# A change to a kernel

A Trainium2 kernel in raw Bass. Each change is traced through the code before it is run; then its result is given, and at the end why.

## The inputs

From the reference program:

~~~python
kernel_name = 'mk_prb_d2_jaxref_r8_3bb18f'
~~~

The reference program's inputs, by name, type and shape:

~~~text
L0_attn_x: float32 [8, 512, 128]
L0_attn_ddlerp_w: float32 [128, 128]
L0_attn_mix_r: float32 [128]
L0_attn_mix_k: float32 [128]
L0_attn_mix_v: float32 [128]
L0_attn_mix_g: float32 [128]
L0_attn_mix_w: float32 [128]
L0_attn_r_w: float32 [128, 128]
L0_attn_k_w: float32 [128, 128]
L0_attn_v_w: float32 [128, 128]
L0_attn_g_w: float32 [128, 128]
L0_attn_w_w: float32 [128, 128]
L0_attn_out_w: float32 [128, 128]
L0_attn_gn_weight: float32 [128]
L0_attn_gn_bias: float32 [128]
L0_ffn_w_qr: float32 [4, 128]
L0_ffn_w_kvr: float32 [4, 128]
L0_ffn_w_q: float32 [4, 512, 128]
L0_ffn_w_kv: float32 [4, 1024, 128]
L0_ffn_w_out: float32 [4, 128, 512]
L0_ffn_null_kv: float32 [2, 4, 8, 1, 64]
L0_ffn_null_token: float32 [1, 1, 128]
L1_attn_W_in: float32 [128, 136]
L1_attn_b_in: float32 [136]
L1_attn_W_g: float32 [136, 8]
L1_attn_b_g: float32 [8]
L1_attn_W_out: float32 [136, 128]
L1_attn_b_out: float32 [128]
L1_ffn_Wq: float32 [128, 2560]
L1_ffn_Wkv: float32 [128, 5120]
L1_ffn_Ws: float32 [128, 40]
L1_ffn_Wd: float32 [128, 40]
L1_ffn_Wo: float32 [64, 640]
~~~

## The kernel

This version passes the check below. Parts that the changes do not touch are left out, as marked.

~~~python
from contextlib import ExitStack
import concourse.bass as bass
from concourse import mybir
F32 = mybir.dt.float32
I32 = mybir.dt.int32
ALU = mybir.AluOpType
ACT = mybir.ActivationFunctionType
X = mybir.AxisListType.X
P = 128
B, T, D = 8, 512, 128
NT = T // P
LN_EPS = 1e-5
AH, ADH = 16, 8
GN_EPS = 0.00064
NPAIR = 4
G, NQ, NK = 4, 128, 64
H, DH = 8, 64
HP = H // 2
# ... lines 19 to 24 stand in the diff
QUERY, KEY, VALUE = range(KINDS)
CW = H * DH
SCALE = DH ** -0.5
NCHUNK = NT * KINDS * E
# ... lines 29 to 36 stand in the diff
T_LAG, M_LAG = D_LAG + 1, D_LAG + 2
A_LAG, Z_LAG, F_LAG = D_LAG + 5, D_LAG + 6, D_LAG + 8
N_LOADS = 18
class Banks:
    def __init__(self, banks, filled, freed, units):
        self.banks, self.filled_sem, self.freed = banks, filled, freed
# ... lines 43 to 45 left out
    def bank(self, name):
        return self.banks[self.where[self.at[name]]]
    def filled(self, name):
        return self.filled_sem, self.at[name] + 1
# ... lines 50 to 54 left out
        before = [m for m in range(n) if self.where[m] == self.where[n]]
# ... lines 56 to 58 left out
    def was_read(self, name):
        return self._read(self.at[name])
def chunk_kind(c):
    return c // (KINDS * E), (KEY, QUERY, VALUE)[c // E % KINDS], c % E
def l0_slots():
    early = [(-0.1, ("dd",)), (0.9, ("tanh",)), (1.9, ("lerp",)), (4.1, ("vr",)), (4.6, ("vre",))]
    a = [[("lerp2",)], [("kw",)], [("kwe",)], [("g",)], [("ge",), ("selq", 0)], [("selq", 1)], [("gq",)], [("gqe",)],
# ... lines 66 to 69 left out
    a += [[("se", G - 1)], [("soft", 0)], [("soft", 1)], [("shift", 0)], [("shift", 1)], [("exp",)], [("sums", 0)],
          [("sums", 1)], [("norm",)], [], [("ptn",)], [("ptne",), ("pt", 0)], [("pte", 0), ("vw", 0)]]
    for g in range(G):
        a.append([("vwe", g)])
        a.append([("o", g)] + ([("pt", g + 1)] if g + 1 < G else []))
# ... lines 75 to 89 stand in the diff
    def add(cost, *stage):
        nonlocal now
        out.append((now, stage))
        now += cost
    add(1.0, "xT")
    add(1.0, "xTe")
    add(2.5, "gates")
    for d in range(1, E):
        add(0.7, "rank", d)
    add(2.5, "sig")
    def att(a):
        for t in range(NT):
            if a == H * t + Z_LAG + 1:
                add(0.0, "ze", t)
        add(1.8, "att", a)
        for t in range(NT):
            if a == H * t + T_LAG:
                add(0.5, "turn", t)
        for t in range(NT):
            if a == H * t + Z_LAG:
                add(0.5, "z", t)
            if a == H * t + F_LAG:
                add(0.5, "fin", t)
    for n in range(NCHUNK + S_LAG):
        add(1.0, "chunk", n)
        if n == 4:
            add(0.5, "state")
        if n >= NCHUNK - 2:
            att(n - NCHUNK + 2)
# ... lines 119 to 124 stand in the diff
    with ctx:
        def sb(name, shape, dt=F32):
            return ctx.enter_context(nc.sbuf_tensor(name, shape, dt))
# ... lines 128 to 138 left out
        ddw_s = sb("ddw_s", [P, D])
        mix_s = sb("mix_s", [P, 5])
        projw_s = sb("projw_s", [P, 5, D])
# ... lines 142 to 147 left out
        M_s = sb("M_s", [P, G, 2, HP, P])
        u9_s = sb("u9_s", [P, G, H + 1])
# ... lines 150 to 157 stand in the diff
        bsi_s = sb("bsi_s", [SD, 1])
        bgt_s = sb("bgt_s", [SD, 1])
# ... lines 160 to 163 left out
        dif = sb("dif", [P, T])
        th = sb("th", [P, T])
        aa = sb("aa", [P, T])
        lp = sb("lp", [P, 2, T])
# ... lines 168 to 199 left out
        xn2 = sb("xn2", [P, NT, D])
        x2T = sb("x2T", [P, T])
        zg = sb("zg", [P, NT * 2 * H * E])
        sg = sb("sg", [P, NT * 2 * H * E])
        wins = sb("wins", [P, NT * 2 * H * E])
        yg = sb("yg", [P, E * CW])
# ... lines 206 to 212 stand in the diff
        nmax = sb("nmax", [P, NATT])
        den = sb("den", [P, NATT])
        rden = sb("rden", [P, NATT])
        st9 = sb("st9", [SD + 1, T])
# ... lines 217 to 222 left out
        bank = [ctx.enter_context(nc.psum_tensor(f"bank{k}", [P, 512], F32)) for k in range(8)]
# ... lines 224 to 227 left out
        def ssem(name):
            s = sem(name)
            step_sems.append(s)
            return s
        p_ld = ssem("p_ld"); p_ldx = [ssem(f"p_ldx{k}") for k in range(2)]; p_ldw = ssem("p_ldw"); p_cst = ssem("p_cst")
        p_bn = ssem("p_bn"); p_nt = ssem("p_nt"); p_xn = ssem("p_xn"); p_wr = ssem("p_wr")
        p_fill = ssem("p_fill"); p_act = ssem("p_act"); p_dve = ssem("p_dve")
        p_top = ssem("p_top"); p_pos = ssem("p_pos"); p_posT = ssem("p_posT"); p_zero = ssem("p_zero")
        p_blk = ssem("p_blk"); p_log = ssem("p_log"); p_st = [ssem(f"p_st{s}") for s in range(2)]; p_misc = ssem("p_misc")
        p_ld2 = ssem("p_ld2")
        ld_x = ssem("ld_x"); ld_xn = ssem("ld_xn"); x1_free = ssem("x1_free"); next_xT = ssem("next_xT")
        ld_posT = ssem("ld_posT"); ld_pos = ssem("ld_pos")
        dif_ready = ssem("dif_ready"); th_done = ssem("th_done"); e_done = ssem("e_done")
        af_ready = ssem("af_ready"); lerp_ready = ssem("lerp_ready")
        r_fill = ssem("r_fill"); r_act = ssem("r_act"); r_dve = ssem("r_dve")
        yT_fill = ssem("yT_fill"); yT_read = ssem("yT_read"); att_fill = ssem("att_fill")
        vr_sent = ssem("vr_sent"); tg_done = ssem("tg_done"); dec_ready = ssem("dec_ready")
        vb_in = [ssem(f"vb_in{s}") for s in range(2)]
        rb_in = [ssem(f"rb_in{s}") for s in range(2)]
        kv_done = ssem("kv_done"); scan_done = ssem("scan_done"); prod_done = ssem("prod_done")
        ot_done = ssem("ot_done")
        sel_ready = ssem("sel_ready"); selT_ready = ssem("selT_ready")
        smt_done = ssem("smt_done"); sig_ready = ssem("sig_ready")
        soft = ssem("soft"); e0_done = ssem("e0_done"); p0_ready = ssem("p0_ready")
        gn = ssem("gn"); sq_done = ssem("sq_done"); gnp = ssem("gnp"); y_ready = ssem("y_ready")
        cnt_s = ssem("cnt_s"); base_s = ssem("base_s"); x0_new = ssem("x0_new"); x1_new = ssem("x1_new")
        x1_copied = ssem("x1_copied"); ln_s = ssem("ln_s")
        t_fill = ssem("t_fill"); t_act = ssem("t_act"); t_dve = ssem("t_dve")
# ... lines 256 to 262 stand in the diff
        zm_ready = ssem("zm_ready"); zt_done = ssem("zt_done")
        lo_sem, hi_sem = step_sems[0].num, step_sems[-1].num
        assert [s.num for s in step_sems] == list(range(lo_sem, hi_sem + 1)), [s.num for s in step_sems]
        p_units = [(f"xT{b}", "act") for b in range(B)]
# ... lines 267 to 270 left out
        r_units = [("dd", "act"), ("v", "act"), ("r", "act"), ("k", "act"), ("w", "act"), ("g", "dve"),
# ... lines 272 to 275 left out
        for g in range(G):
            r_units += [(f"pt{g}", "act"), (f"vw{g}", "dve"), (f"o{g}", "act")]
# ... lines 278 to 284 stand in the diff
            if s[0] == "chunk" and k < NCHUNK:
                y_units.append((f"y{k}", "dve", k % 3 if k + 1 < NCHUNK else 0))
            if s[0] == "chunk" and 0 <= k - Q_LAG < NCHUNK and chunk_kind(k - Q_LAG)[1:] == (QUERY, E - 1):
                t_units.append((f"q{chunk_kind(k - Q_LAG)[0]}", "act", 0))
            if s[0] == "chunk" and 0 <= k - K_LAG < NCHUNK and chunk_kind(k - K_LAG)[1:] == (KEY, E - 1):
                t_units.append((f"k{chunk_kind(k - K_LAG)[0]}", "act", 1))
            if s[0] == "att" and k < NATT:
                y_units.append((f"s{k}", "act", k % 2 if k > 0 else 2))
            if s[0] == "att" and 0 <= k - PT_LAG < NATT:
                t_units.append((f"pt{k - PT_LAG}", "act"))
            if s[0] == "turn":
# ... lines 296 to 300 left out
        TB = Banks(bank[2:4], t_fill, {"act": t_act, "dve": t_dve, "si": si_read}, t_units)
# ... lines 302 to 381 left out
        first = [(when, ("l0",) + s) for when, s in l0_slots()]
        second = [(when, ("l1",) + s) for when, s in l1_slots()]
        L0 = [s for _, s in first]
        L1 = [s for _, s in second]
        BODY = [s for _, s in sorted(first + second, key=lambda u: u[0])]
        @block.sync
        def _(sp):
# ... lines 389 to 392 left out
                             x[b].rearrange("(t p) d -> p t d", p=P)).then_inc(p_ldx[b * 2 // B], 16)
            loads = [(stage["wq"], wqn), (stage["wk"], wkn), (stage["wv"], wvn), (stage["wo"], won),
# ... lines 395 to 401 stand in the diff
            for dst, src in loads:
                sp.dma_start(dst, src, allow_slow_non_contiguous=True).then_inc(p_ld, 16)
            assert len(loads) == N_LOADS
            for b in range(B):
# ... lines 406 to 408 left out
                sp.wait_ge(p_act, PB.was_read(f"xT{b}")[1])
# ... lines 410 to 424 left out
            sp.wait_ge(p_ld2, 16 * len(loads2))
# ... lines 426 to 431 left out
            def stages_of(l0_b, l1_b):
# ... lines 433 to 444 left out
                def l0_kwe():
                    sp.wait_ge(af_ready, 2)
                    sp.wait_ge(dif_ready, 1)
                    sp.wait_ge(*RB.filled("dd"))
                    sp.dma_start(xTp[:, 1:T + 1], xT_d[bass.ds(l0_b + 1, 1)].rearrange("a p t -> (a p) t")).then_inc(next_xT, 16)
                def pair(dst, src, q, s):
# ... lines 451 to 453 left out
                def l0_vre():
                    sp.wait_ge(*RB.was_read("v"))
                    sp.dma_start(v_d, vf).then_inc(vr_sent, 16)
                    sp.wait_ge(*RB.was_read("r"))
# ... lines 458 to 467 left out
                def l1_store():
                    sp.wait_ge(*TB.was_read(f"f{NT - 1}"))
# ... lines 470 to 476 left out
            load, st, _ = stages_of(0, None)
# ... lines 478 to 482 left out
            with sp.Fori(0, B - 1) as i:
                load, st, store = stages_of(i + 1, i)
# ... lines 485 to 489 left out
            _, st, store = stages_of(None, B - 1)
# ... lines 491 to 494 left out
        def _(gp):
            gp.memset(ident[:, :], 0.0).then_inc(p_cst, 1)
            gp.wait_ge(p_cst, 1)
            gp.affine_select(out=ident[:, :], in_=ident[:, :], compare_op=ALU.not_equal, fill=1.0, base=0,
                             pattern=[[-1, P]], channel_multiplier=1).then_inc(p_cst, 1)
            gp.iota(iota1[:, :], [[1, P]], base=1, channel_multiplier=0,
                    allow_small_or_imprecise_dtypes=True).then_inc(p_cst, 1)
            gp.iota(iotac[:, :], [[1, 1]], base=1, channel_multiplier=1,
                    allow_small_or_imprecise_dtypes=True).then_inc(p_cst, 1)
            gp.iota(rank0[:, :], [[1, E]], base=0, channel_multiplier=0,
                    allow_small_or_imprecise_dtypes=True).then_inc(p_cst, 1)
# ... lines 506 to 515 stand in the diff
                gp.wait_ge(vb_in[q % 2], 16 * (q // 2 + 1))
                gp.tensor_tensor(vb[:, q % 2, :, :], vb[:, q % 2, :, :],
                                 kf[:, :].unsqueeze(1).broadcast_to((P, 2, T)), ALU.mult).then_inc(kv_done, 1)
            def l0_prod(q):
# ... lines 520 to 522 left out
            def l0_norm():
# ... lines 524 to 527 left out
            def l0_gnsq():
                gp.wait_ge(gn, 2)
                gp.tensor_tensor(lp[:, 0, :], th[:, :], th[:, :], ALU.mult).then_inc(sq_done, 1)
            def l0_gn3():
# ... lines 532 to 537 left out
                gp.wait_ge(*RB.was_read("g"))
# ... lines 539 to 551 left out
            def l1_chunk(n):
# ... lines 553 to 556 left out
                if kind != QUERY and e > 0:
                    gp.wait_ge(y_dve, YB.was_read(f"y{c}")[1])
# ... lines 559 to 562 left out
            def l1_att(a):
                t, r = divmod(a - M_LAG, H)
                if r == 0 and 0 <= t < NT:
                    gp.wait_ge(*TB.was_read(f"o{t}"))
                    if t > 0:
                        gp.wait_ge(*TB.filled(f"z{t - 1}"))
# ... lines 569 to 575 stand in the diff
            step_over(gp, 2)
            with gp.Fori(0, B - 1) as i:
                run(st, BODY)
                step_over(gp, i + 3)
            run(st, L1)
        @block.scalar
        def _(act):
            act.preload_act_table_set("exp_and_others")
            for b in range(B):
                act.wait_ge(*PB.filled(f"xT{b}"))
# ... lines 586 to 588 left out
                act.activation(xt_ev[:, b % 2, :], PB.bank(f"xT{b}")[:, :], ACT.Copy).then_inc(p_act, 1)
            for k in range(4 * G):
                act.wait_ge(*PB.filled(f"fold{k}"))
                g, which = k // 4, k % 4
                dst, scale = (A_s, SCALE) if which < 2 else (M_s, 1.0)
                act.activation(dst[:, g, which % 2, :, :].rearrange("p a b -> p (a b)"), PB.bank(f"fold{k}")[:, :],
                               ACT.Copy, scale=scale).then_inc(p_act, 1)
            act.wait_ge(*PB.filled("u"))
            act.activation(u9_s[:, :, 0:H], PB.bank("u")[:, 0:G * H].rearrange("p (g h) -> p g h", g=G),
                           ACT.Copy, scale=SCALE).then_inc(p_act, 1)
            act.wait_ge(*PB.filled("nvw"))
            act.activation(nvw_s[:, :, :].rearrange("p g d -> p (g d)"), PB.bank("nvw")[0:G * H, :], ACT.Copy).then_inc(p_act, 1)
            act.wait_ge(*PB.filled("wf"))
            act.activation(wfold_s[:, :], PB.bank("wf")[:, 0:D], ACT.Copy).then_inc(p_act, 1)
            act.wait_ge(*PB.filled("ws9"))
            act.activation(ws9_s[:, :], PB.bank("ws9")[0:SD + 1, 0:D], ACT.Copy).then_inc(p_act, 1)
            step_over(act, 1)
            def copy(unit, banks, dst, src, scale=1.0):
                act.wait_ge(*banks.filled(unit))
                act.activation(dst, src, ACT.Copy, scale=scale).then_inc(banks.free_sem(unit), 1)
            def l0_tanh():
                act.wait_ge(*RB.filled("dd"))
                act.activation(th[:, :], RB.bank("dd")[:, :], ACT.Tanh).then_inc(r_act, 1)
                act.wait_ge(r_act, 1)
                act.activation(th[:, :], th[:, :], ACT.Tanh, scale=0.5).then_inc(th_done, 1)
            def l0_vre():
                copy("v", RB, vf, RB.bank("v")[:, :])
                copy("r", RB, rf, RB.bank("r")[:, :])
            def l0_kwe():
                copy("k", RB, kf[:, :], RB.bank("k")[:, :])
                act.wait_ge(*RB.filled("w"))
                act.activation(dec[:, 1:T], RB.bank("w")[:, 1:T], ACT.Tanh, scale=0.5).then_inc(r_act, 1)
            def l0_ge():
                act.wait_ge(*RB.filled("g"))
                act.activation(silu[:, :], RB.bank("g")[:, :], ACT.Tanh, scale=0.5).then_inc(tg_done, 1)
# ... lines 624 to 627 left out
            def l0_smalle():
                act.wait_ge(*RB.was_read("small"))
                act.activation(smt[:, :], sm[:, :], ACT.Tanh, scale=0.5).then_inc(smt_done, 1)
# ... lines 631 to 642 left out
            def l0_yTe():
                act.wait_ge(yT_fill, 1)
                act.activation(lp[:, 1, :], NBK[:, :], ACT.Copy).then_inc(yT_read, 1)
            def l1_xTe():
                copy("xT", TB, x2T[:, :], TB.bank("xT")[:, :])
# ... lines 648 to 656 stand in the diff
                    if 0 <= c < NCHUNK and chunk_kind(c)[1:] == (kind, E - 1):
                        t = chunk_kind(c)[0]
                        copy(f"{u}{t}", TB, qk[:, kind, :, t * P:(t + 1) * P],
                             TB.bank(f"{u}{t}")[:, :].rearrange("p (c n) -> p c n", c=HP))
            def l1_att(a):
                if a < NATT:
# ... lines 663 to 665 left out
                    if a >= 3:
                        act.wait_ge(*TB.filled(f"pt{a - 3}"))
                    act.activation(pr[:, a % 3, :], YB.bank(f"s{a}")[:, :], ACT.Exp, bias=nmax[:, a:a + 1],
# ... lines 669 to 674 left out
            def l1_ze(t):
                act.wait_ge(*TB.filled(f"z{t}"))
                act.activation(zT[:, 0:2, :].rearrange("p a b -> p (a b)"), TB.bank(f"z{t}")[:, 0:2 * P],
                               ACT.Copy).then_inc(zt_done, 1)
                act.activation(zT[0:DH, 2, :], TB.bank(f"z{t}")[0:DH, 2 * P:3 * P], ACT.Copy).then_inc(t_act, 1)
            st = {("l0", "tanh"): l0_tanh, ("l0", "vre"): l0_vre, ("l0", "kwe"): l0_kwe, ("l0", "ge"): l0_ge,
                  ("l0", "gqe"): l0_gqe, ("l0", "gke"): l0_gke, ("l0", "smalle"): l0_smalle, ("l0", "axe"): l0_axe,
                  ("l0", "exp"): l0_exp, ("l0", "ptne"): l0_ptne, ("l0", "pte"): l0_pte, ("l0", "oe"): l0_oe,
                  ("l0", "yTe"): l0_yTe, ("l1", "xTe"): l1_xTe, ("l1", "gates"): l1_gates,
                  ("l1", "chunk"): l1_chunk, ("l1", "att"): l1_att, ("l1", "ze"): l1_ze}
            run(st, L0)
            step_over(act, 2)
            with act.Fori(0, B - 1) as i:
                run(st, BODY)
                step_over(act, i + 3)
            run(st, L1)
        @block.tensor
        def _(pe):
            def open_(banks, unit):
                f = banks.free_for(unit)
                if f is not None:
                    pe.wait_ge(*f)
                return banks.bank(unit)
            def logits(b):
                pe.wait_ge(*PB.was_read(f"xT{b}"))
# ... lines 700 to 706 stand in the diff
                src, k = (xa, b) if b < 4 else (xb, b - 4)
                for t in range(NT):
# ... lines 709 to 714 left out
            for g in range(G):
                for which in range(4):
                    bk = open_(PB, f"fold{4 * g + which}")
# ... lines 718 to 739 left out
            pe.matmul(bk[0:SD + 1, 0:D], ident[0:SD + 1, 0:SD + 1], wout9_s, start=False, stop=True).then_inc(p_fill, 1)
# ... lines 741 to 744 left out
            pe.matmul(bk[0:SD, SD:SD + 1], wg8_s, bin8_s, start=False, stop=True).then_inc(p_fill, 1)
# ... lines 746 to 750 left out
            def l0_dd():
                bk = open_(RB, "dd")
                pe.matmul(bk[:, :], ddw_s[:, :], xTp[:, 0:T], start=True, stop=True).then_inc(r_fill, 1)
            def project(m):
                bk = open_(RB, "vrkw"[m])
                pe.wait_ge(lerp_ready, m + 1)
# ... lines 757 to 804 left out
            def l0_wsum(q):
                bk = NBK
                pe.wait_ge(prod_done, q + 1)
                for j in range(2):
                    for t in range(NT):
                        first, last = q == 0 and j == 0 and t == 0, q == NPAIR - 1 and j == 1
# ... lines 811 to 839 left out
            def l0_o(g):
                bk = open_(RB, f"o{g}")
                pe.wait_ge(*RB.was_read(f"pt{g}"))
                pe.wait_ge(*RB.was_read(f"vw{g}"))
# ... lines 844 to 846 left out
            def l0_scat():
                bk = open_(RB, "scat")
                pe.wait_ge(selT_ready, 1)
                pe.wait_ge(*RB.was_read(f"o{G - 1}"))
# ... lines 851 to 855 left out
            def l1_xT():
                bk = open_(TB, "xT")
                for t in range(NT):
                    mm = pe.transpose(bk[:, t * P:(t + 1) * P], xn2[:, t, :], ident[:, :])
                mm.then_inc(t_fill, 1)
            def l1_gates():
                bk = open_(TB, "gates")
                pe.wait_ge(*TB.was_read("xT"))
                n = 2 * H * E
# ... lines 865 to 873 stand in the diff
                    bk = open_(YB, f"y{n}")
                    pe.matmul(bk[:, :], x2T[:, t * P:(t + 1) * P], wqkv_s[:, kind, e, :], start=True, stop=True)\
                      .then_inc(y_fill, 1)
                c = n - Q_LAG
                if 0 <= c < NCHUNK and chunk_kind(c)[1] == QUERY:
                    t, _, e = chunk_kind(c)
                    u = f"q{t}"
                    bk = open_(TB, u) if e == 0 else TB.bank(u)
                    pe.wait_ge(y_dve, YB.was_read(f"y{c}")[1])
# ... lines 883 to 887 left out
                    mm.then_inc(t_fill if e == E - 1 else tr_part, 1)
                c = n - K_LAG
                if 0 <= c < NCHUNK and chunk_kind(c)[1:] == (KEY, E - 1):
# ... lines 891 to 895 left out
                    mm.then_inc(t_fill, 1)
            def l1_att(a):
                if a < NATT:
# ... lines 899 to 901 left out
                    if a == 0:
                        pe.wait_ge(*TB.was_read(f"q{NT - 1}"))
# ... lines 904 to 906 left out
                if 0 <= n < NATT:
                    bk = open_(TB, f"pt{n}")
                    pe.wait_ge(*YB.was_read(f"s{n}"))
                    for c in range(NT):
                        mm = pe.transpose(bk[:, c * P:(c + 1) * P], pr[:, n % 3, c * P:(c + 1) * P], ident[:, :])
                    mm.then_inc(t_fill, 1)
                n = a - PV_LAG
                if 0 <= n < NATT and n % 2 == 1:
                    t, h = n // H, n % H
                    if n == 1:
                        pe.wait_ge(sum_add, adds_before(NCHUNK))
                        pe.wait_ge(*YB.was_read("s0"))
                    if t > 0 and h == 1:
                        pe.wait_ge(o_read, t)
                    pe.wait_ge(*TB.was_read(f"pt{n}"))
# ... lines 922 to 961 left out
            st = {("l0", "dd"): l0_dd, ("l0", "vr"): l0_vr, ("l0", "kw"): l0_kw, ("l0", "g"): l0_g, ("l0", "gq"): l0_gq,
# ... lines 963 to 974 left out
        def _(dve):
# ... lines 976 to 980 left out
            for b in range(B):
                for k in range(2):
                    last = dve.tensor_copy(wr_pad[:, b, k * 32 + b * G:k * 32 + (b + 1) * G], qkr_s[:, k * G:(k + 1) * G])
            last.then_inc(p_blk, 1)
# ... lines 985 to 988 left out
            for half in range(2):
# ... lines 990 to 992 left out
                for n in tiles:
                    last = dve.bn_stats(stats[:, n, :], batch(n // NT)[:, n % NT * D:(n % NT + 1) * D])
                last.then_inc(p_bn, 1)
                dve.wait_ge(p_bn, 2 * half + 1)
                for n in tiles:
                    last = dve.bn_aggr(mv[:, n, :], stats[:, n, :])
                last.then_inc(p_bn, 1)
# ... lines 1000 to 1004 left out
                for n in tiles:
                    xt = batch(n // NT)[:, n % NT * D:(n % NT + 1) * D]
                    dve.tensor_scalar(xt, xt, mv[:, n, 0:1], ly[:, n:n + 1], ALU.subtract, ALU.mult).then_inc(p_xn, 1)
# ... lines 1008 to 1010 left out
            dve.tensor_copy(bcol9[:, SD:SD + 1], bin_s)
            for hp in range(2):
                ps = slice(hp * DH, (hp + 1) * DH)
                dve.tensor_copy(nkb[ps, :, :, hp], nkt[ps, :, :])
                for g in range(G):
                    first = g * H + hp
                    dve.tensor_copy(nvb[ps, g, first:first + 34 * (HP - 1) + 1:34], nvt[ps, g, :])
# ... lines 1018 to 1024 stand in the diff
            for k in range(ROUNDS_Q):
                rows = slice(0, 64 if k < ROUNDS_K else 32)
# ... lines 1027 to 1038 left out
            for k in range(2):
                last = dve.tensor_copy(posTb[:, :, :, k, :],
                                       LG[:, 0:NT * 64].rearrange("p (t k b g) -> p k b t g", t=NT, k=2, b=B)[:, k])
# ... lines 1042 to 1048 stand in the diff
                dve.wait_ge(th_done, 1)
                dve.wait_ge(dif_ready, 1)
                dve.scalar_tensor_tensor(out=th[:, :], in0=th[:, :], scalar=1.0, in1=dif[:, :],
                                         op0=ALU.add, op1=ALU.mult).then_inc(e_done, 1)
                dve.wait_ge(e_done, 1)
                dve.scalar_tensor_tensor(out=aa[:, :], in0=th[:, :], scalar=0.5, in1=xTp[:, 0:T],
# ... lines 1055 to 1073 stand in the diff
                dve.tensor_scalar(dec[:, 1:T], dec[:, 1:T], half, half, ALU.mult, ALU.add).then_inc(dec_ready, 1)
                dve.wait_ge(tg_done, 1)
                dve.wait_ge(*RB.filled("g"))
# ... lines 1077 to 1087 left out
            def l0_gqe():
                dve.wait_ge(*RB.filled("gq"))
# ... lines 1090 to 1097 left out
                dve.reciprocal(rcnt[:, :], rcnt[:, :]).then_inc(cnt_s, 1)
# ... lines 1099 to 1108 left out
            def l0_smalle():
                dve.wait_ge(*RB.filled("small"))
                dve.tensor_copy(sm[:, :], RB.bank("small")[:, 0:G * (H + 1) + G]).then_inc(r_dve, 1)
                dve.wait_ge(*RB.was_read("small"))
                dve.tensor_copy(snull.rearrange("p (g h) -> p g h", g=G),
                                sm[:, 0:G * (H + 1)].rearrange("p (g n) -> p g n", g=G)[:, :, 0:H]).then_inc(soft, 1)
            def l0_se(g):
                dve.wait_ge(*RB.filled(f"s{g}"))
# ... lines 1117 to 1119 left out
            def l0_soft(half):
                dve.wait_ge(*RB.was_read(f"s{G - 1}"))
# ... lines 1122 to 1165 left out
            def l0_gn2():
# ... lines 1167 to 1169 left out
                dve.tensor_reduce(va[:, :], lp[:, 0, :].rearrange("p (n k) -> p n k", k=ADH), X, ALU.add).then_inc(gn, 1)
# ... lines 1171 to 1175 left out
            def l0_x0():
# ... lines 1177 to 1180 left out
            def l0_join():
                x3 = xq[:, :].rearrange("p (t d) -> p t d", t=NT)
                dve.wait_ge(*RB.filled("scat"))
                dve.wait_ge(cnt_s, 5)
                dve.tensor_tensor(x3, RB.bank("scat")[:, :].rearrange("p (t d) -> p t d", t=NT),
                                  rcnt[:, :].unsqueeze(2).broadcast_to((P, NT, D)), ALU.mult).then_inc(r_dve, 1)
                dve.wait_ge(*RB.was_read("scat"))
                dve.wait_ge(x0_new, 1)
                dve.tensor_tensor(xr[:, :, :], xr[:, :, :], x3, ALU.add).then_inc(x1_new, 1)
            def l0_ln():
                dve.wait_ge(x1_new, 1)
                for t in range(NT):
                    last = dve.bn_stats(stats[:, t, :], xr[:, t, :])
                last.then_inc(ln_s, 1)
                dve.wait_ge(ln_s, 1)
                for t in range(NT):
                    last = dve.bn_aggr(mv[:, t, :], stats[:, t, :])
                last.then_inc(ln_s, 1)
# ... lines 1199 to 1202 left out
                for t in range(NT):
                    dve.tensor_scalar(xn2[:, t, :], xr[:, t, :], mv[:, t, 0:1], ly[:, t:t + 1],
                                      ALU.subtract, ALU.mult)
            NG = NT * 2 * H
            z3 = zg[:, :].rearrange("p (n e) -> p n e", e=E)
            w3 = wins[:, :].rearrange("p (n e) -> p n e", e=E)
            def l1_gates():
                dve.wait_ge(*TB.filled("gates"))
# ... lines 1211 to 1235 stand in the diff
                dve.scalar_tensor_tensor(out=g4[:, :, 1, :], in0=g4[:, :, 1, :], scalar=SCALE, in1=m4[:, :, 1, :],
                                         op0=ALU.mult, op1=ALU.mult).then_inc(gates_ready, 1)
# ... lines 1238 to 1244 stand in the diff
                dve.wait_ge(*TB.filled("si"))
                dve.scalar_tensor_tensor(out=inp, in0=TB.bank("si")[0:SD, :], scalar=bsi_s[:, 0:1], in1=inp,
                                         op0=ALU.add, op1=ALU.mult).then_inc(si_read, 1)
                dve.wait_ge(sc_s, 2)
                dve.wait_ge(*TB.was_read("si"))
                dve.tensor_tensor_scan(st9[0:SD, :], gate, inp, 0.0, ALU.mult, ALU.add).then_inc(st_ready, 1)
                dve.wait_ge(st_ready, 1)
            g5 = sg[:, :].rearrange("p (t k h e) -> p t k h e", t=NT, k=2, h=H)
            def l1_chunk(n):
# ... lines 1254 to 1257 left out
                if kind == QUERY:
                    old = [k for k in range(c) if chunk_kind(k)[1] == QUERY]
                    if len(old) >= 3:
                        ot, _, oe = chunk_kind(old[-3])
                        if oe == E - 1:
                            dve.wait_ge(*TB.filled(f"q{ot}"))
                        else:
                            dve.wait_ge(tr_part, sum(1 for k in old[:-2] if chunk_kind(k)[2] < E - 1))
                elif e == 0:
                    if kind == KEY and t >= 2:
                        dve.wait_ge(*TB.filled(f"k{t - 2}"))
                elif adds_before(c) >= 3:
                    dve.wait_ge(sum_add, adds_before(c) - 2)
                dve.wait_ge(*YB.filled(f"y{c}"))
# ... lines 1272 to 1275 left out
            def l1_att(a):
                t, r = divmod(a - D_LAG, H)
                if r == 0 and 0 <= t < NT:
                    hs = slice(t * H, (t + 1) * H)
                    dve.wait_ge(*YB.was_read(f"s{H * t + H - 1}"))
                    dve.reciprocal(rden[:, hs], den[:, hs]).then_inc(rden_s, 1)
                    dve.wait_ge(pv_done, HP * (t + 1))
                    dve.tensor_copy(oo[:, 1, :], OBK[:, :]).then_inc(o_read, 1)
                if a < NATT:
                    dve.wait_ge(*YB.filled(f"s{a}"))
# ... lines 1286 to 1292 left out
            def l1_turn(t):
# ... lines 1294 to 1297 left out
                dve.wait_ge(*TB.filled(f"o{t}"))
# ... lines 1299 to 1301 left out
                if t + 1 == NT:
                    dve.wait_ge(*TB.was_read(f"o{t}"))
                    dve.wait_ge(*TB.filled(f"z{t - 1}"))
                    masked(dve, t, 1, zm_dve)
            def l1_fin(t):
                dve.wait_ge(*TB.filled(f"f{t}"))
# ... lines 1308 to 1314 stand in the diff
                  ("l0", "shift"): l0_shift, ("l0", "ln"): l0_ln,
                  ("l1", "gates"): l1_gates, ("l1", "rank"): l1_rank, ("l1", "sig"): l1_sig, ("l1", "state"): l1_state, ("l1", "chunk"): l1_chunk,
                  ("l1", "att"): l1_att, ("l1", "turn"): l1_turn, ("l1", "fin"): l1_fin}
            run(st, L0)
            step_over(dve, 2)
            with dve.Fori(0, B - 1) as i:
                run(st, BODY)
                step_over(dve, i + 3)
            run(st, L1)
# ... lines 1324 to 1367 left out
~~~

## The check

Each version is built for the chip and then run in the instruction-level simulator with its race detector on. The run must end, and the outputs must be finite and agree with the reference within bounds. A version can fail by a data race, a semaphore race, a deadlock, NaN or inf, wrong values, a read of memory that it has not written, or a refusal by the build. The simulator fills memory that was never written with NaN and refuses most reads of bytes that still belong to an earlier tile. The race detector takes semaphore waits and drains, with what follows from them, as order. Queue order serves between TensorE's matmuls and transposes, except in the row-tile case below; on another engine it does not order a compute instruction's write after an earlier compute instruction's read, whatever the distance. It also counts as data races, when nothing orders them, two engines on one PSUM bank and 32-partition quadrant, reads included; two matmuls from different row tiles of one tiling mode into one bank and quadrant; and two Pool instructions in which different Q7 cores both read or both write the same 16 partitions, the cores being counted from each operand's start partition. A wait on an engine's compute instruction covers its earlier compute instructions. Most reads of SBUF or PSUM bytes last written under another tensor's name are refused, padding included.

## Change 1, to the kernel above

~~~diff
--- before.py
+++ after.py
@@ -19,6 +19,7 @@
 NKEY = NK + 1
 PICKED = -3.0e38
 ROUNDS_Q, ROUNDS_K = NQ // 8, NK // 8
+GT_ROW = 32
 SD = 8
 E, TOPK = 5, 3
 KINDS = 3
@@ -29,8 +30,8 @@
 NATT = NT * H
 Z_LO, Z_HI = -88.7, 16.6355
 G_LAG, Q_LAG, S_LAG, K_LAG = 1, 3, 2, 5
-A_FROM, A_TO = 10.6, 146.0
-W_FROM, W_TO = 24.0, 134.0
+A_KNOTS = ((0.0, 10.9), (0.5, 75.0), (1.0, 143.0))
+W_KNOTS = ((0.0, 24.0), (1.0, 134.0))
 PT_LAG, PV_LAG = 2, 3
 HALF = H // 2
 D_LAG = PV_LAG + H
@@ -75,15 +76,17 @@
         a.append([("oe", g)] + ([("pte", g + 1)] if g + 1 < G else []))
         if g + 1 < G:
             a.append([("vw", g + 1)])
-    a += [[("scat",)], [("join",)], [("ln",)]]
     w = [[("kv", 0)], [("scan", 0)], [("kv", 1)], [("prod", 0)], [("scan", 1)], [("wsum", 0)], [("prod", 1)], [("kv", 2)],
          [("wsum", 1)], [("scan", 2)], [("kv", 3)], [("prod", 2)], [("scan", 3)], [("wsum", 2)], [("prod", 3)],
          [("wsum", 3)], [("gn1",)], [("gnsq",)], [("gn2",)], [("gn3",)], [("yT",)], [("yTe",)], [("att",)],
          [("base",)], [("x0",)]]
-    out = list(early)
-    for slots, first, last in ((a, A_FROM, A_TO), (w, W_FROM, W_TO)):
+    tail = [(LAST_TURN + 0.1, ("scat",)), (LAST_TURN + 0.2, ("join",)), (LAST_TURN + 0.3, ("ln",))]
+    out = early + tail
+    for slots, knots in ((a, A_KNOTS), (w, W_KNOTS)):
         for k, slot in enumerate(slots):
-            out += [(first + (last - first) * k / (len(slots) - 1), u) for u in slot]
+            share = k / (len(slots) - 1)
+            (s0, t0), (s1, t1) = [pair for pair in zip(knots, knots[1:]) if share <= pair[1][0]][0]
+            out += [(t0 + (t1 - t0) * (share - s0) / (s1 - s0), u) for u in slot]
     return sorted(out, key=lambda u: u[0])
 def l1_slots():
     out, now = [], 0.0
@@ -119,6 +122,7 @@
     for a in range(S_LAG + 2, NATT - H + F_LAG + 1):
         att(a)
     return out
+LAST_TURN = dict((s, when) for when, s in l1_slots())[("turn", NT - 1)]
 def layers(nc, x, ddw, mixes, projw, gnw, gnb, qkr, wqn, wkn, wvn, won, nkT, nvT, null_token,
            winT, winT8, wcat, wg, wg8, bin_, bin8, bg, wout, wout9, wqkv, wsd, wor, out):
     ctx = ExitStack()
@@ -150,8 +154,8 @@
         nvw_s = sb("nvw_s", [G * H, G, D])
         wqkv_s = sb("wqkv_s", [P, KINDS, E, CW])
         wsd_s = sb("wsd_s", [P, 2 * H * E])
-        wsi_s = sb("wsi_s", [P, SD])
-        wgt_s = sb("wgt_s", [P, SD])
+        wst_s = sb("wst_s", [P, GT_ROW + SD])
+        wsi_s, wgt_s = wst_s[:, 0:SD], wst_s[:, GT_ROW:GT_ROW + SD]
         wfold_s = sb("wfold_s", [P, D])
         ws9_s = sb("ws9_s", [SD + 1, D])
         wor_s = sb("wor_s", [P, 3, D])
@@ -206,7 +210,7 @@
         qk = sb("qk", [P, 2, HP, T])
         vv = sb("vv", [P, NT, CW])
         pr = sb("pr", [P, 3, T])
-        beat = pr[:, 1, 0:NT * 2 * H * (E - 1)]
+        beat = pr[:, 1:3, :].rearrange("p a b -> p (a b)")
         pt = sb("pt", [P, 3, NT, P])
         oo = sb("oo", [P, 2, CW])
         zT = sb("zT", [P, 3, P])
@@ -256,7 +260,7 @@
         y_fill = ssem("y_fill"); y_act = ssem("y_act"); y_dve = ssem("y_dve")
         si_read = ssem("si_read")
         o_read = ssem("o_read")
-        ex_s = ssem("ex_s"); rank_s = ssem("rank_s"); gates_ready = ssem("gates_ready")
+        ex_s = ssem("ex_s"); rank_s = ssem("rank_s"); sig_s = ssem("sig_s"); gt_read = ssem("gt_read"); gates_ready = ssem("gates_ready")
         sc_s = ssem("sc_s"); st_ready = ssem("st_ready")
         sum_add = ssem("sum_add"); max_done = ssem("max_done"); rden_s = ssem("rden_s")
         tr_part = ssem("tr_part"); half_add = ssem("half_add"); zm_dve = ssem("zm_dve"); pv_done = ssem("pv_done")
@@ -278,7 +282,7 @@
         r_units += [("scat", "dve")]
         RB = Banks(bank[5:7], r_fill, {"act": r_act, "dve": r_dve}, r_units)
         NBK = bank[7]
-        t_units = [("xT", "act"), ("gates", "dve"), ("si", "si"), ("gt", "act")]
+        t_units = [("xT", "act"), ("gates", "dve"), ("si", "si")]
         y_units = []
         for _, s in l1_slots():
             k = s[1] if len(s) > 1 else None
@@ -395,7 +399,7 @@
                      (nkt, nkT), (nvt, nvT), (winT_s, winT), (winT8_s, winT8), (wg_s, wg), (wg8_s, wg8),
                      (bin_s, bin_), (bin8_s, bin8), (bg_s, bg), (wout_s, wout), (wout9_s, wout9),
                      (bsi_s[:, :], bin8), (gnw_s[:, :], gnw.partition_broadcast(P)), (gnb_s[:, :], gnb.partition_broadcast(P))]
-            loads2 = [(wsi_s[:, :], wcat), (ddw_s[:, :], ddw), (mix_s[:, :], mixes), (projw_s[:, :, :], projw[:, 0:5, :]),
+            loads2 = [(wsi_s, wcat), (ddw_s[:, :], ddw), (mix_s[:, :], mixes), (projw_s[:, :, :], projw[:, 0:5, :]),
                      (oww_s[:, :], projw[:, 5, :]), (null_s[:, :], null_token.partition_broadcast(P)),
                      (wqkv_s[:, :, :, :], wqkv), (wsd_s[:, :], wsd), (wor_s[:, 0:2, :], wor[0:2].rearrange("c p m -> p c m")),
                      (wor_s[0:DH, 2, :], wor[2, 0:DH])]
@@ -506,10 +510,25 @@
             gp.memset(xTp[:, 0:1], 0.0).then_inc(p_cst, 1)
             gp.memset(dec[:, 0:1], 0.0).then_inc(p_cst, 1)
             gp.memset(st9[:, :], 1.0).then_inc(p_cst, 1)
+            gp.memset(wst_s[:, SD:GT_ROW], 0.0).then_inc(p_cst, 1)
             gp.memset(onesr, 1.0).then_inc(p_cst, 1)
             step_over(gp, 1)
             def l0_dd():
                 gp.tensor_tensor(dif[:, :], xTp[:, 1:T + 1], xTp[:, 0:T], ALU.subtract).then_inc(dif_ready, 1)
+            def lerp(m):
+                gp.scalar_tensor_tensor(out=lp[:, m % 2, :], in0=dif[:, :], scalar=mix_s[:, m:m + 1], in1=aa[:, :],
+                                        op0=ALU.mult, op1=ALU.add).then_inc(lerp_ready, 1)
+            def l0_lerp():
+                gp.wait_ge(af_ready, 2)
+                for m in range(2):
+                    lerp(m)
+            def l0_lerp2():
+                for m in range(2, 4):
+                    gp.wait_ge(*RB.filled("vr"[m - 2]))
+                    lerp(m)
+            def l0_kwe():
+                gp.wait_ge(*RB.filled("k"))
+                lerp(4)
             def l0_kv(q):
                 if q == 0:
                     gp.wait_ge(*RB.was_read("k"))
@@ -569,7 +588,8 @@
                     masked(gp, t, 0, zm_ready)
                     if t + 1 < NT:
                         masked(gp, t, 1, zm_ready)
-            st = {("l0", "dd"): l0_dd, ("l0", "kv"): l0_kv, ("l0", "prod"): l0_prod, ("l0", "norm"): l0_norm,
+            st = {("l0", "dd"): l0_dd, ("l0", "lerp"): l0_lerp, ("l0", "lerp2"): l0_lerp2, ("l0", "kwe"): l0_kwe,
+                  ("l0", "kv"): l0_kv, ("l0", "prod"): l0_prod, ("l0", "norm"): l0_norm,
                   ("l0", "gnsq"): l0_gnsq, ("l0", "gn3"): l0_gn3, ("l0", "base"): l0_base,
                   ("l1", "xT"): l1_xT, ("l1", "chunk"): l1_chunk, ("l1", "att"): l1_att}
             run(st, L0)
@@ -648,9 +668,9 @@
             def l1_gates():
                 act.wait_ge(*TB.was_read("gates"))
                 act.activation(sg[:, :], zg[:, :], ACT.Exp, scale=-1.0).then_inc(ex_s, 1)
-                act.wait_ge(*TB.filled("gt"))
-                act.activation(xn2[0:SD, :, :].rearrange("p a b -> p (a b)"), TB.bank("gt")[0:SD, :], ACT.Tanh,
-                               bias=bgt_s[:, 0:1], scale=0.5).then_inc(t_act, 1)
+                act.wait_ge(*TB.filled("si"))
+                act.activation(xn2[0:SD, :, :].rearrange("p a b -> p (a b)"), TB.bank("si")[GT_ROW:GT_ROW + SD, :], ACT.Tanh,
+                               bias=bgt_s[:, 0:1], scale=0.5).then_inc(gt_read, 1)
             def l1_chunk(n):
                 for kind, u, lag in ((QUERY, "q", Q_LAG), (KEY, "k", K_LAG)):
                     c = n - lag
@@ -700,7 +720,7 @@
                 pe.matmul(LG[0:64, :], wr_pad[:, b, :], xt_ev[:, b % 2, :], start=(b == 0), stop=(b == B - 1))\
                   .then_inc(p_log, 1)
             pe.wait_ge(p_blk, 1)
-            pe.wait_ge(p_cst, 9)
+            pe.wait_ge(p_cst, 10)
             for b in range(B):
                 bk = open_(PB, f"xT{b}")
                 pe.wait_ge(p_xn, NT * (b + 1))
@@ -865,9 +885,8 @@
                 for t in range(NT):
                     mm = pe.matmul(bk[:, t * n:(t + 1) * n], x2T[:, t * P:(t + 1) * P], wsd_s[:, :], start=True, stop=True)
                 mm.then_inc(t_fill, 1)
-                for u, w in (("si", wsi_s), ("gt", wgt_s)):
-                    bk = open_(TB, u)
-                    pe.matmul(bk[0:SD, :], w[:, :], x2T[:, :], start=True, stop=True).then_inc(t_fill, 1)
+                bk = open_(TB, "si")
+                pe.matmul(bk[0:GT_ROW + SD, :], wst_s[:, :], x2T[:, :], start=True, stop=True).then_inc(t_fill, 1)
             def l1_chunk(n):
                 if n < NCHUNK:
                     t, kind, e = chunk_kind(n)
@@ -1018,7 +1037,7 @@
             dve.tensor_copy(u9_s[:, :, H], qkr_s[:, 0:G])
             dve.tensor_scalar(gnw_s[:, :], gnw_s[:, :], 0.5, None, ALU.mult)
             dve.tensor_scalar(gnb_s[:, :], gnb_s[:, :], 0.5, None, ALU.mult).then_inc(p_blk, 3)
-            dve.wait_ge(p_cst, 9)
+            dve.wait_ge(p_cst, 10)
             dve.wait_ge(p_log, B)
             dve.tensor_copy(lgw, LG[0:64, :]).then_inc(p_top, 1)
             n = 1
@@ -1042,7 +1061,7 @@
             last.then_inc(p_pos, 1)
             dve.wait_ge(*PB.filled("wmisc"))
             wm = PB.bank("wmisc")
-            dve.tensor_copy(wgt_s[:, :], wm[:, 0:SD])
+            dve.tensor_copy(wgt_s, wm[:, 0:SD])
             dve.tensor_scalar(bgt_s[:, :], wm[0:SD, SD:SD + 1], bg_s, 0.5, ALU.add, ALU.mult).then_inc(p_dve, 1)
             step_over(dve, 1)
             def l0_lerp():
@@ -1055,19 +1074,6 @@
                                          op0=ALU.mult, op1=ALU.add).then_inc(af_ready, 1)
                 dve.scalar_tensor_tensor(out=dif[:, :], in0=th[:, :], scalar=-0.5, in1=dif[:, :],
                                          op0=ALU.mult, op1=ALU.add).then_inc(af_ready, 1)
-                dve.wait_ge(af_ready, 2)
-                for m in range(2):
-                    lerp(m)
-            def lerp(m):
-                dve.scalar_tensor_tensor(out=lp[:, m % 2, :], in0=dif[:, :], scalar=mix_s[:, m:m + 1], in1=aa[:, :],
-                                         op0=ALU.mult, op1=ALU.add).then_inc(lerp_ready, 1)
-            def l0_lerp2():
-                for m in range(2, 4):
-                    dve.wait_ge(*RB.filled("vr"[m - 2]))
-                    lerp(m)
-            def l0_kwe():
-                dve.wait_ge(*RB.filled("k"))
-                lerp(4)
             def l0_ge():
                 half = 0.5 * 0.6065306597126334
                 dve.wait_ge(*RB.was_read("w"))
@@ -1211,25 +1217,29 @@
                 dve.tensor_scalar(zg[:, :], TB.bank("gates")[:, 0:NG * E], Z_HI, Z_LO, ALU.min, ALU.max).then_inc(t_dve, 1)
                 dve.tensor_copy(w3, rank0[:, :].unsqueeze(1).broadcast_to((P, NG, E))).then_inc(rank_s, 1)
                 dve.wait_ge(*TB.was_read("gates"))
+                for d in range(1, E):
+                    dve.tensor_tensor(beats(d), z3[:, :, 0:E - d], z3[:, :, d:E], ALU.is_ge).then_inc(rank_s, 1)
+            def beats(d):
+                first = sum(NG * (E - k) for k in range(1, d))
+                return beat[:, first:first + NG * (E - d)].rearrange("p (n e) -> p n e", e=E - d)
             def l1_rank(d):
-                n = 1 + 3 * (d - 1)
-                b3 = beat[:, 0:NG * (E - d)].rearrange("p (n e) -> p n e", e=E - d)
-                if d > 1:
-                    dve.wait_ge(rank_s, n)
-                dve.tensor_tensor(b3, z3[:, :, 0:E - d], z3[:, :, d:E], ALU.is_ge).then_inc(rank_s, 1)
+                n = E + 2 * (d - 1)
+                dve.wait_ge(rank_s, n)
+                dve.tensor_tensor(w3[:, :, 0:E - d], w3[:, :, 0:E - d], beats(d), ALU.add).then_inc(rank_s, 1)
+                if d == 1:
+                    dve.wait_ge(ex_s, 1)
+                    dve.tensor_scalar(sg[:, :], sg[:, :], 1.0, None, ALU.add).then_inc(sig_s, 1)
                 dve.wait_ge(rank_s, n + 1)
-                dve.tensor_tensor(w3[:, :, 0:E - d], w3[:, :, 0:E - d], b3, ALU.add).then_inc(rank_s, 1)
-                dve.wait_ge(rank_s, n + 2)
-                dve.tensor_tensor(w3[:, :, d:E], w3[:, :, d:E], b3, ALU.subtract).then_inc(rank_s, 1)
+                dve.tensor_tensor(w3[:, :, d:E], w3[:, :, d:E], beats(d), ALU.subtract).then_inc(rank_s, 1)
+                if d == 1:
+                    dve.wait_ge(sig_s, 1)
+                    dve.reciprocal(sg[:, :], sg[:, :]).then_inc(sig_s, 1)
             def l1_sig():
-                n = 1 + 3 * (E - 1)
+                n = E + 2 * (E - 1)
                 dve.wait_ge(rank_s, n)
                 dve.tensor_scalar(wins[:, :], wins[:, :], E - TOPK - 0.5, None, ALU.is_gt).then_inc(rank_s, 1)
-                dve.wait_ge(ex_s, 1)
-                dve.tensor_scalar(sg[:, :], sg[:, :], 1.0, None, ALU.add).then_inc(rank_s, 1)
-                dve.wait_ge(rank_s, n + 2)
-                dve.reciprocal(sg[:, :], sg[:, :]).then_inc(rank_s, 1)
-                dve.wait_ge(rank_s, n + 3)
+                dve.wait_ge(rank_s, n + 1)
+                dve.wait_ge(sig_s, 2)
                 g4 = sg[:, :].rearrange("p (t k n) -> p t k n", t=NT, k=2)
                 m4 = wins[:, :].rearrange("p (t k n) -> p t k n", t=NT, k=2)
                 dve.tensor_tensor(g4[:, :, 0, :], g4[:, :, 0, :], m4[:, :, 0, :], ALU.mult).then_inc(gates_ready, 1)
@@ -1238,7 +1248,7 @@
                 dve.wait_ge(gates_ready, 2)
             def l1_state():
                 gate, inp = xn2[0:SD, :, :].rearrange("p a b -> p (a b)"), pr[0:SD, 0, :]
-                dve.wait_ge(*TB.was_read("gt"))
+                dve.wait_ge(gt_read, 1)
                 dve.tensor_scalar(inp, gate, -0.5, 0.5, ALU.mult, ALU.add).then_inc(sc_s, 1)
                 dve.wait_ge(sc_s, 1)
                 dve.tensor_scalar(gate, gate, 0.5, 0.5, ALU.mult, ALU.add).then_inc(sc_s, 1)
@@ -1308,7 +1318,7 @@
                 if t == 0:
                     dve.wait_ge(x1_copied, 1)
                 dve.tensor_tensor(x1[:, t, :], x1[:, t, :], TB.bank(f"f{t}")[:, 0:D], ALU.add).then_inc(t_dve, 1)
-            st = {("l0", "lerp"): l0_lerp, ("l0", "lerp2"): l0_lerp2, ("l0", "kwe"): l0_kwe, ("l0", "ge"): l0_ge, ("l0", "x0"): l0_x0,
+            st = {("l0", "lerp"): l0_lerp, ("l0", "ge"): l0_ge, ("l0", "x0"): l0_x0,
                   ("l0", "selq"): l0_selq, ("l0", "gqe"): l0_gqe, ("l0", "gke"): l0_gke, ("l0", "scan"): l0_scan,
                   ("l0", "smalle"): l0_smalle, ("l0", "se"): l0_se, ("l0", "soft"): l0_soft, ("l0", "sums"): l0_sums,
                   ("l0", "vwe"): l0_vwe, ("l0", "gn1"): l0_gn1, ("l0", "gn2"): l0_gn2, ("l0", "join"): l0_join,
~~~

### Trace

1. Hunks in order.
- Constants: `GT_ROW = 32`. A_FROM/A_TO and W_FROM/W_TO become `A_KNOTS` and `W_KNOTS`.
- `l0_slots`: scat, join and ln move to `LAST_TURN + 0.1..0.3`; the other slots are spread piecewise.
- `LAST_TURN` is computed at module level.
- `wsi_s` and `wgt_s` become slices of `wst_s` [128, 40].
- `beat` grows to `pr[:, 1:3, :]`.
- Semaphores `sig_s` and `gt_read` are new; unit "gt" leaves `t_units`.
- The wsi load takes the slice.
- Pool: a memset of columns 8..31 of `wst_s`, and the five lerps with their stages.
- ACT gates: reads partitions 32..39 of "si" and increments `gt_read`.
- PE: `p_cst` 10, and one matmul with 40 output partitions.
- DVE: `p_cst` 10, wgt copy, lerps removed, rank and sigmoid reordered, state waits on `gt_read`, stage table trimmed.

2. `p_cst`. Pool increments: ident memset 1, affine_select 2, three iotas 5, xTp 6, dec 7, st9 8, wst 9, onesr 10. The old total was 9, matching the old waits. Both printed waits now say 10. This closes exactly.

3. `wst_s` bytes. Columns 0..7 come by DMA `(wsi_s, wcat)`, 8..31 by the memset, and 32..39 by `dve.tensor_copy(wgt_s, wm[:, 0:SD])`. All are under the name `wst_s`, disjoint, and before `step_over(·, 1)`; SP waits `p_ld2` for its loads. PE reads all 40 columns in `l1_gates`, after `step_over`. No NaN reaches rows 8..31. The growth is 24 columns, 96 bytes.

4. Combined matmul. `bk[0:GT_ROW + SD, :]` is 40 partitions by 512 fp32, one bank, stationary 128x40, moving `x2T`. It writes quadrants 0 and 1 with start=True. DVE reads [0:8] (quadrant 0), ACT reads [32:40] (quadrant 1). The Trainium skill's PSUM page says different quadrants of one bank may be accessed together, so the two readers cannot collide.
ACT input starts at 32 while output and bias start at 0. Each operand has its own start address, 32 is a quadrant start, and all cover eight partitions. The Trainium skill states no equal-start rule for ACTIVATE; a small build risk stays.

5. Who frees the bank? "si" is freed by `si_read` only, and that is DVE's increment. Does the next opener overwrite what ACT still reads? DVE in `l1_state` runs `dve.wait_ge(gt_read, 1)` before the ops that lead to the `si_read` increment. So si_read=1 implies ACT's read ended. PE opens q0 at n=8 (c=5, Q_LAG 3), state is at n=4. The order is transitive and closed.

6. Unit list without "gt". Fill counts: xT 1, gates 2, si 3, then q/k. PE performs three fills in that order, and both counts come from `at[name]`. q and k name slots 0 and 1. If the default placement goes by index, pt0 moves to the other bank, behind k3 (read at n=54) rather than q3 (n=57); both are PE-earlier. The lines that choose the default are left out. `free_for` is derived from `where`, so no count is hard-wired in printed lines.

7. Beats. NG = 4*2*8 = 64. Sizes for d=1..4: 256, 192, 128, 64, offsets 0, 256, 448, 576, end 640, within 1024. They are disjoint, so four back-to-back writes do not clash. They read `zg` after `TB.was_read("gates")`. `inp` uses pr slot 0, untouched. ACT's exp into slots 1 and 2 comes at att 1 and 2, its nmax bias coming from DVE work queued behind the last rank op; a wait on it covers earlier DVE reads. The exact exp wait stands in left-out lines, but slot 1 already had this need.

8. rank_s counts. w3 copy 1, beats 2..5. d=1: wait 5, add gives 6, wait 6, subtract gives 7. d=2: n=7, giving 9. d=4: n=11, giving 13. `l1_sig` n=13, is_gt gives 14, wait 14. Matches. Add then subtract overlap in w3, separated by the wait. sig_s: +1 gives 1 after ex_s, wait 1, reciprocal gives 2, wait 2 before g4. Both sigmoid operations are ordered.
Does the earlier ex_s wait cycle? ACT's Exp needs only `TB.was_read("gates")`, incremented by DVE at the gates stage before rank 1. No cycle.

9. Lerps on Pool. Operands lp, dif, mix_s and aa are all SBUF, starting at partition 0; mix_s is a [P,1] pointer scalar. Pool has no PSUM operand here. Whether the builder accepts `scalar_tensor_tensor` on Pool is not stated by the Trainium skill; it is a normal two-input elementwise form.
Data: `gp.wait_ge(af_ready, 2)` covers aa and dif from DVE. lerp 0 and 1 write different halves. lerp 2 rewrites lp[0] after filled("v"), and PE's v waited lerp_ready 1. lerp 3 follows filled("r"); lerp 4 follows filled("k"), whose source was lp[0] of m=2. So WAW on Pool and WAR against PE are both ordered. PE waits see 1..5 from a single engine.

10. Waits lost on DVE with the block. DVE no longer waits af_ready, filled v, r, k. Could it overwrite dif, aa or lp under a Pool read? `l0_ge` waits `RB.filled("g")`, and g needs the fifth lerp, so DVE work after that is behind all Pool reads. SP's xTp reload waits af_ready 2, dif_ready 1 and filled dd; the lerps do not read xTp. Pool's gnsq write of lp[0] is behind `gn`, far behind g.

11. Stage order. Pool lerp at 1.9 waits DVE's same stage, while DVE there waits only ACT tanh (0.9) and dif. PE vr is at 4.1, lerp2 at 10.9, then kw, kwe, g. Each wait points backward or to a same-stage partner that does not wait back, so there is no cycle.

12. Tail. l1 time: 9.8 before chunks; after 62 chunks, state and four atts it is 79.5. Att 36 starts at 79.5 + 32*1.8 + 4.5 = 141.6, turn 3 at 143.4. Tail is 143.5, 143.6, 143.7; the a list ends at 143.0 with oe 3, and w at 134 with x0. So scat follows o3 and oe3, join follows scat and x0. The last share is exactly 1.0 and meets `share <= 1.0`; the middle share picks the first pair. With 48 slots, about 2.7 apart in the first half, ge lies near 22, before kv 0 at 24. `LAST_TURN` exists before `layers` calls `l0_slots`. ln writes xn2 long after state used it as gate.

13. Names. `beats` is defined before `run`; DVE's table drops lerp2 and kwe, Pool's gains them. `sig_s` and `gt_read` are inside the contiguous step semaphores, so `step_over` covers them.

14. Weighing. No fault found. The riskiest new access is ACT's read of rows 32..39 in a bank freed only by DVE, closed by `dve.wait_ge(gt_read, 1)` ahead of `si_read`. Remaining doubt: the build's view of the Pool instruction and the shifted ACT operand, and left-out users of shared buffers. The forecast is a pass.

Verdict before the run: it passes the check (chance of passing: 81 in 100).

### Result

The version was refused by the build.

~~~text
ValueError: I-255: Engine Pool is invalid for TensorScalarPtr instruction. Must be DVE. A scalar_tensor_tensor runs only on the Vector engine (DVE), and the compiler refuses the program. Use nc.vector.scalar_tensor_tensor
  line 595, in _: run(st, L0)
  line 385, in run: f(*s[2:])
  line 524, in l0_lerp: lerp(m)
  line 519, in lerp: gp.scalar_tensor_tensor(out=lp[:, m % 2, :], in0=dif[:, :], scalar=mix_s[:, m:m + 1], in1=aa[:, :],
~~~

## Trying a fix

The message refuses the `gp.scalar_tensor_tensor` inside `lerp`, reached from `l0_lerp` at its first `lerp(m)`: this form runs on DVE only. Step 9 of the trace named the doubt and then took the form as acceptable. The change set it off by moving `lerp` from `dve` to `gp`. All five lerps go through this one line; no other printed Pool line uses the form. A repair that leaves them on Pool must form `dif * mix + aa` from instructions that Pool takes. `gp.tensor_tensor` with a broadcast input already stands in `l0_kv`, so a product and a sum serve. The sum reads what the product wrote on the same engine, so a semaphore wait must stand between them. `lerp_ready` must still rise once per lerp, because PE waits for `m + 1`.

~~~diff
--- before.py
+++ after.py
@@ -243,5 +243,5 @@
         ld_posT = ssem("ld_posT"); ld_pos = ssem("ld_pos")
         dif_ready = ssem("dif_ready"); th_done = ssem("th_done"); e_done = ssem("e_done")
-        af_ready = ssem("af_ready"); lerp_ready = ssem("lerp_ready")
+        af_ready = ssem("af_ready"); lerp_ready = ssem("lerp_ready"); lerp_mul = ssem("lerp_mul")
         r_fill = ssem("r_fill"); r_act = ssem("r_act"); r_dve = ssem("r_dve")
         yT_fill = ssem("yT_fill"); yT_read = ssem("yT_read"); att_fill = ssem("att_fill")
@@ -517,6 +517,8 @@
                 gp.tensor_tensor(dif[:, :], xTp[:, 1:T + 1], xTp[:, 0:T], ALU.subtract).then_inc(dif_ready, 1)
             def lerp(m):
-                gp.scalar_tensor_tensor(out=lp[:, m % 2, :], in0=dif[:, :], scalar=mix_s[:, m:m + 1], in1=aa[:, :],
-                                        op0=ALU.mult, op1=ALU.add).then_inc(lerp_ready, 1)
+                gp.tensor_tensor(lp[:, m % 2, :], dif[:, :], mix_s[:, m:m + 1].broadcast_to((P, T)),
+                                 ALU.mult).then_inc(lerp_mul, 1)
+                gp.wait_ge(lerp_mul, m + 1)
+                gp.tensor_tensor(lp[:, m % 2, :], lp[:, m % 2, :], aa[:, :], ALU.add).then_inc(lerp_ready, 1)
             def l0_lerp():
                 gp.wait_ge(af_ready, 2)
~~~

Both instructions are forms that Pool already runs here, all operands start at partition 0, and `lerp_mul` reaches `m + 1` before each sum. The waits for v, r and k stand ahead of the product, so PE's earlier reads of `lp` are finished; `lerp_ready` still ends at 5. `ssem` keeps the new semaphore among those that are stepped over. The remaining risk is a fault that the refusal hid, such as ACT's operand at partition 32. A pass is expected. Chance of passing: 77 in 100.

The patched version passed the check.

The run confirms that Pool takes the product with a broadcast `mix_s` and the sum, and that `lerp_mul` orders them for the check; the patched version was not run on a chip. It cures the fault and keeps the lerps on Pool, as two instructions each. "a semaphore wait must stand between them" is too strong: the check also takes a drain as order. Moving `lerp` back to `dve` would give up that part. That PE's earlier reads of `lp` are finished at the waits for v, r and k rests on left-out lines, because the matmuls of `project` are not printed; the passing run bears it out.

## Why change 1 failed

The deciding rule comes from the build: an instruction is legal only on the engines that have it, whatever its operands and waits. Before the change `lerp` was issued as `dve.scalar_tensor_tensor`, so the rule was met. Semaphores, data and timing play no part in the refusal. The patched version uses `tensor_tensor`, which Pool already ran in `l0_dd` and `l0_kv`.

On a chip. The build refuses this version, so no program exists and nothing reaches a chip.

The trace in hindsight. Step 9 went wrong. It asked whether the builder accepts the instruction on Pool and went on because it is "a normal two-input elementwise form". That inferred legality from the arithmetic.

The printed code gave a hint, though no proof. Each printed `scalar_tensor_tensor` of the passing kernel is issued as `dve.`, while the printed two-input arithmetic on `gp` is `tensor_tensor`. In the call inside `lerp` the change altered only the engine.

Step 14 named the doubt again, yet ranked a semaphore-ordered PSUM read as the riskiest new access. The waits that step 9 followed for `lp` do hold, and the patched version keeps them ahead of the product.

To carry over. When a change moves an instruction to another engine, check the instruction's own legality there before its waits and operands; for `scalar_tensor_tensor` the build accepts only the Vector engine.
